# A change to a kernel

A Trainium2 kernel in raw Bass. Each change is traced through the code before it is run; then its result is given, and at the end why.

## The inputs

The reference program's inputs, by name, type and shape:

~~~text
x: float32 [625, 512]
src: int32 [20625]
dst: int32 [20625]
L0_gnn_t0: float32 [1]
L0_gnn_mw1_0: float32 [512, 1024]
L0_gnn_mb1_0: float32 [1024]
L0_gnn_mlg_0: float32 [1024]
L0_gnn_mlb_0: float32 [1024]
L0_gnn_mw2_0: float32 [1024, 512]
L0_gnn_mb2_0: float32 [512]
L0_gnn_t1: float32 [1]
L0_gnn_mw1_1: float32 [512, 1024]
L0_gnn_mb1_1: float32 [1024]
L0_gnn_mlg_1: float32 [1024]
L0_gnn_mlb_1: float32 [1024]
L0_gnn_mw2_1: float32 [1024, 512]
L0_gnn_mb2_1: float32 [512]
L0_gnn_t2: float32 [1]
L0_gnn_mw1_2: float32 [512, 1024]
L0_gnn_mb1_2: float32 [1024]
L0_gnn_mlg_2: float32 [1024]
L0_gnn_mlb_2: float32 [1024]
L0_gnn_mw2_2: float32 [1024, 512]
L0_gnn_mb2_2: float32 [512]
L0_gnn_lng_1: float32 [512]
L0_gnn_lnb_1: float32 [512]
L0_gnn_lng_2: float32 [512]
L0_gnn_lnb_2: float32 [512]
L0_gnn_cw: float32 [1536, 512]
L0_gnn_cb: float32 [512]
L0_mix_Wq: float32 [512, 512]
L0_mix_bq: float32 [512]
L0_mix_Wk: float32 [512, 512]
L0_mix_bk: float32 [512]
L0_mix_Wv: float32 [512, 512]
L0_mix_bv: float32 [512]
L0_mix_Wp: float32 [512, 512]
L0_mix_bp: float32 [512]
L0_mix_gamma_q: float32 [1]
L0_mix_beta_q: float32 [1]
L0_mix_gamma_k: float32 [1]
L0_mix_beta_k: float32 [1]
L0_mix_qG1: float32 [64, 64]
L0_mix_qG2: float32 [64, 64]
L0_mix_kG1: float32 [64, 64]
L0_mix_kG2: float32 [64, 64]
L0_ffn_router_w: float32 [64, 512]
L0_ffn_bias: float32 [64]
L0_ffn_shared_w_gate: float32 [2, 256, 512]
L0_ffn_shared_w_up: float32 [2, 256, 512]
L0_ffn_shared_w_down: float32 [2, 512, 256]
L0_ffn_w_gate: float32 [64, 256, 512]
L0_ffn_w_up: float32 [64, 256, 512]
L0_ffn_w_down: float32 [64, 512, 256]
~~~

## The kernel

This version passes the check below. Parts that the changes do not touch are left out, as marked.

~~~python
from contextlib import ExitStack
import concourse.bass as bass
from concourse import mybir
F32 = mybir.dt.float32
F32R = mybir.dt.float32r
BF16 = mybir.dt.bfloat16
F16 = mybir.dt.float16
I32 = mybir.dt.int32
ACT = mybir.ActivationFunctionType
ALU = mybir.AluOpType
AX = mybir.AxisListType
RMAX = bass.bass_isa.ReduceOp.max
N = 625
T = 125
NT = N // T
D = 512
H = 1024
P = 128
KD = D // P
KH = H // P
TP = N + 1
HALVES = [(0, 314), (314, 312)]
NL = 3
# ... lines 24 to 27 left out
E = 64
F = 256
TOPK = 6
CAP = int(N * TOPK * 2.0 / E)
# ... lines 32 to 37 left out
NW = 63
LIFT = 40.0
AGG_BANK = [0, 2, 6, 0, 2]
COL_LG, COL_LB, COL_BQ, COL_BK, COL_S = 0, 24, 48, 52, 56
def gps_kernel(nc, x, src, dst, cols, rows, w1, w2, cw, wmix, gmix, router, rbias, shared, experts, out):
    xn2 = nc.dram_tensor("xn2_scratch", (N, D), F32, kind="Internal").ap()
    slot_dram = nc.dram_tensor("slot_scratch", (E * CAP, 4), I32, kind="Internal").ap()
    yrow = nc.dram_tensor("yrow_scratch", (N * TOPK, D), F32, kind="Internal").ap()
    with ExitStack() as ctx:
        base = [16512]
        def sb(name, shape, dt, at=None):
            size = {F32: 4, F32R: 4, I32: 4, BF16: 2, F16: 2}[dt]
            for s in shape[1:]:
                size *= s
            if at is None:
                at = base[0]
                base[0] += -(-size // 32) * 32
                assert base[0] <= 229344, (name, base[0])
            return nc.alloc_sbuf_tensor_at(name, shape, dt, offset=at)
        sems = {}
        def S(name):
            if name not in sems:
                sems[name] = ctx.enter_context(nc.semaphore(name))
            return sems[name]
        RG_WORDS = 5008 + 8192 + 4096 + 10240 + 6250
        rg_at = base[0]
        RG = sb("split_operands", [P, RG_WORDS], F32R)
# ... lines 65 to 84 left out
        W1 = pair(o_w1, KD, H)
# ... lines 86 to 100 left out
        RW = sb("router_weights", [P, KD, E], F32, at=rg_at + 4 * o_at)
# ... lines 102 to 104 left out
        RING = [sb(f"expert_weights{r}", [P, WE], F32, at=rg_at + 4 * (17296 + r * WE)) for r in range(UNROLL)]
        XO = sb("x_out", [T, NT, D], F32)
        XC = sb("x_cur", [T, NT, D], F32)
        fg_at = base[0]
        FG = sb("work", [P, 13312], F32)
        def fg(o, *dims, p=P):
            n = 1
            for q in dims:
                n *= q
            v = FG[0:p, o:o + n]
            if len(dims) == 2:
                v = v.rearrange("p (a b) -> p a b", a=dims[0])
            if len(dims) == 3:
                v = v.rearrange("p (a b c) -> p a b c", a=dims[0], b=dims[1])
            return v
        HN = fg(0, NT, D, p=T)
        STG = [fg(2560 + 2048 * i, 2048) for i in range(2)]
        BC1 = fg(6656, H, p=T)
        BC2, BCG, BCB = [fg(7680 + 512 * i, D, p=T) for i in range(3)]
        YY = [fg(9216 + 1024 * i, H, p=T) for i in range(2)]
        RR = fg(11264, 8 * T)
        EE = [fg(11264 + 512 * i, D, p=T) for i in range(2)]
# ... lines 127 to 132 stand in the diff
        iota_i = fg(2560, N + 1, p=T).bitcast(I32)
        los, his = [fg(NT * CH * i, NT, CH, p=1) for i in range(2)]
        gidx = fg(3200, 2, CH, p=1)
        gsteps = fg(1800, NT, NG, p=1)
        gidx_i = fg(3540, CH, p=1).bitcast(I32)
        iota_h = FG[0:T, 3720:3720 + 313].bitcast(F16)
        member = FG[0:T, 4040:4040 + 413].bitcast(BF16)
        srcf = fg(4460, 2 * CH, p=T)
        dstrel = fg(4800, NT, 2 * CH, p=T)
        one_hot_src = FG[0:T, 6656:6656 + G * 313].bitcast(BF16).rearrange("p (g n) -> p g n", g=G)
        one_hot_dst = FG[0:T, 8224:8224 + G * 63].bitcast(BF16).rearrange("p (g n) -> p g n", g=G)
        srci = fg(8544, CH, p=T).bitcast(I32)
        dsti = fg(8712, CH, p=T).bitcast(I32)
        ge = fg(8880, CH, p=T)
        adj = fg(9216, 2, N, p=T)
        zero_b = FG[0:T, 10600:10856].bitcast(BF16)
        LOG, PRB, MSK, KRK, POS, GAT = [fg(320 * i, NT, E, p=T) for i in range(6)]
        ADR = fg(2560, NT, E, p=T)
        BYK = fg(2880, NT, TOPK, E, p=T)
        PAY = fg(4800, NT, TOPK, 4, p=T).bitcast(I32)
        adr_f = fg(4920, NT, TOPK, p=T)
        adr_i = fg(4950, NT, TOPK, p=T).bitcast(I32)
        eoff_i = fg(4980, E, p=T).bitcast(I32)
        eoff = fg(5044, E, p=T)
        MSKB = FG[0:T, 5120:5120 + 160].bitcast(BF16).rearrange("p (t e) -> p t e", t=NT)
        GR = fg(6656, 3, NT * E, p=T)
        RBC = fg(7640, E, p=T)
        SIL = [fg(7720 + 256 * i, F, p=P) for i in range(2)]
        HG = [fg(8232 + 256 * i, F, p=P) for i in range(2)]
        HTF = [fg(8744 + 256 * i, 2 * CAP) for i in range(2)]
        XE = [fg(9256 + 480 * i, KD * CAP) for i in range(2)]
        XG = [fg(10216 + 512 * i, D, p=CAP) for i in range(4)]
        OS = [fg(0 + 512 * i, D, p=CAP) for i in range(4)]
        YL = [rg(TOPK * D * i, TOPK, D, p=T).bitcast(F32) for i in range(NT)]
        ysum = fg(9216, D, p=T)
        ones_f = fg(12288, P, p=T)
        ident = sb("ident", [P, P], F32)
        colp = sb("colp", [P, NW], F32)
# ... lines 171 to 176 stand in the diff
        st_m = sb("st_m", [T, 2, 6], F32)
        mv_m = sb("mv_m", [T, 4], F32)
        st_o = sb("st_o", [T, 1, 6], F32)
        mv_o = sb("mv_o", [T, 4], F32)
        zmx = sb("zmx", [T, NT + 3], F32)
        lohi = sb("lohi", [1, 2, NT], F32)
        lohi_i = sb("lohi_i", [1, 2, NT], I32)
        tri = sb("tri", [T, T], BF16)
        ones_b = sb("ones_b", [T, P], BF16)
        slots = sb("slots", [CAP, E, 4], I32)
        tok_c = sb("tok_c", [CAP, UNROLL], I32)
        row_c = sb("row_c", [CAP, UNROLL], I32)
        r8 = sb("r8", [T, NT, 8], F32)
        rsm = sb("rsm", [T, 4, NT], F32)
        rden = sb("rden", [T, 8], F32)
        ps = ctx.enter_context(nc.psum_tensor("ps", [P, 8, 512], F32))
        pe, dve, act, pool, sp = nc.tensor, nc.vector, nc.scalar, nc.gpsimd, nc.sync
        def f(ap):
            return ap.bitcast(F32)
        def mm3(o, a, b, start, stop):
            pe.matmul(o, a[1], b[0], start=start, stop=False)
            pe.matmul(o, a[0], b[1], start=False, stop=False)
# ... lines 199 to 216 left out
        def v1(ins):
            vstep[0] += 1
            ins.then_inc(S("vector_step"), 1)
            dve.wait_ge(S("vector_step"), vstep[0])
# ... lines 221 to 226 left out
        def g1(ins):
            gstep[0] += 1
            ins.then_inc(S("pool_step"), 1)
            pool.wait_ge(S("pool_step"), gstep[0])
# ... lines 231 to 242 left out
        for L in range(NL):
# ... lines 244 to 247 left out
            for k in range(2):
                piece(f"w2_{L}{k}", w2v[L][:, 4 * k:4 * k + 4, :], sub(W2, A_, cut(4 * k, 4), A_), ("agg_ps", NT * (L + 1)))
# ... lines 250 to 252 left out
            piece(f"sd{s}", shared[s, :, KD * 2 * F:WE].rearrange("p (k n) -> p k n", k=2), SD[s], gone)
        order = {n: i for i, (n, _, _, _) in enumerate(plan)}
        def staged(i):
            parts = plan[i][2][0]
            n = 1
            for q in parts.shape[1:]:
                n *= q
            v = STG[i % 2][:, 0:n]
            return v.rearrange("p (k n) -> p k n", k=parts.shape[1])
        def split_hi(name):
            i = order[name]
            act.wait_ge(S(f"stage_in{i % 2}"), 16 * (i // 2 + 1) + (16 if i >= order["g"] and i % 2 == order["g"] % 2 else 0))
            free = plan[i][3]
            if free:
                act.wait_ge(S(free[0]), free[1])
            act.activation(plan[i][2][0], staged(i), ACT.Copy).then_inc(S("weight_hi"), 1)
        def split_lo(name):
            i = order[name]
            dve.wait_ge(S("weight_hi"), i + 1)
            dve.tensor_tensor(plan[i][2][1], staged(i), f(plan[i][2][0]), ALU.subtract).then_inc(S("weight_lo"), 1)
        def weights(name):
            pe.wait_ge(S("weight_lo"), order[name] + 1)
        block = ctx.enter_context(nc.Block())
# ... lines 276 to 285 stand in the diff
                    sp.wait_ge(S("weight_lo"), i - 1)
                if name == "g":
                    sp.wait_ge(S("stage_zero"), 1)
                    gv = staged(i)
                    sp.dma_start(gv[0:64, :, 0:64], gmix.rearrange("g p n -> p g n")).then_inc(S(f"stage_in{i % 2}"), 16)
                    sp.dma_start(gv[64:128, :, 64:128], gmix.rearrange("g p n -> p g n")).then_inc(S(f"stage_in{i % 2}"), 16)
                else:
                    sp.dma_start(staged(i), plan[i][1]).then_inc(S(f"stage_in{i % 2}"), 16)
            for n in ("wv", "wk"):
                load(n)
            sp.dma_start(srci, src).then_inc(S("edges_in"), 16)
            sp.dma_start(dsti, dst).then_inc(S("edges_in"), 16)
            for n in ("g", "wq", "wp"):
# ... lines 299 to 309 stand in the diff
                if L:
                    sp.wait_ge(S("x_next"), NT * L)
                sp.dma_start(BC1, rows[r:r + H].partition_broadcast(T)).then_inc(S("rows_in"), 16)
                sp.dma_start(BC2, rows[r + H:r + H + D].partition_broadcast(T)).then_inc(S("rows_in"), 16)
                r += H + D
                if L:
                    sp.dma_start(BCG, rows[r:r + D].partition_broadcast(T)).then_inc(S("rows_in"), 16)
                    sp.dma_start(BCB, rows[r + D:r + 2 * D].partition_broadcast(T)).then_inc(S("rows_in"), 16)
                    r += 2 * D
                for n in (f"w1_{L}0", f"w1_{L}1", f"cw_{L}", f"w2_{L}0", f"w2_{L}1"):
                    load(n)
            sp.wait_ge(S("agg_ps"), NT * NL)
            sp.dma_start(RW[:], router.rearrange("(k p) n -> p k n", p=P)).then_inc(S("rw_in"), 16)
            load("sg0")
            load("sd0")
            sp.wait_ge(S("x_next"), NT * NL)
            sp.dma_start(RBC, rbias.partition_broadcast(T)).then_inc(S("rbias_in"), 16)
            load("sg1")
            load("sd1")
            sp.wait_ge(S("fin_norm"), NT)
            sp.dma_start(xn2.rearrange("(t p) f -> p t f", p=T), XC[:]).then_inc(S("xn2_out"), 16)
            sp.wait_ge(S("w2_ps"), NT * NL)
            def load_expert(e, r):
                sp.dma_start(RING[r][:], experts[e].rearrange("a p n -> (a p) n")).then_inc(S(f"ring_in{r}"), 16)
            for r in range(UNROLL):
                if r == UNROLL - 1:
                    sp.wait_ge(S("router_ps"), NT)
                load_expert(cut(r, 1), r)
            sp.wait_ge(S("slots_out"), 16 * NT * TOPK)
            sp.dma_start(slots[:], slots_view).then_inc(S("tables"), 16)
            with sp.Fori(1, E // UNROLL) as i:
                for r in range(UNROLL):
                    sp.wait_ge(S("o_ps"), UNROLL * i + r - 3)
                    load_expert(bass.ds(UNROLL * i + r, 1), r)
            for r in range(UNROLL):
                sp.wait_ge(S(f"y_out{r}"), 16 * (E // UNROLL))
            for t in range(NT):
                sp.dma_start(YL[t], yrow[750 * t:750 * (t + 1), :].rearrange("(p a) n -> p a n", p=T)).then_inc(S(f"y_in{t}"), 16)
            for t in range(NT):
                sp.wait_ge(S("y_sum"), t + 1)
                sp.dma_start(out[T * t:T * (t + 1), :], XO[:, t, :]).then_inc(S("out_done"), 16)
            sp.wait_ge(S("out_done"), 16 * NT)
        @block.gpsimd
        def _(eng):
            g1(pool.memset(ident[:], 0.0))
# ... lines 355 to 360 stand in the diff
            pool.memset(f(XT[1][:, :, N:TP]), 0.0)
            pool.memset(f(KV[0]), 0.0)
            pool.memset(f(KV[1]), 0.0).then_inc(S("pool_consts"), 1)
            g1(pool.memset(tri[:], 1.0))
            pool.affine_select(out=tri[:], in_=tri[:], compare_op=ALU.is_gt, fill=0.0, base=0,
                               pattern=[[1, T]], channel_multiplier=-1)
            pool.memset(ones_b[:], 1.0).then_inc(S("pool_consts"), 1)
            def rsqrt(o, i, n, wait, value, done):
                pool.wait_ge(S(wait), value)
                pool.tensor_tensor(o, i, mhalf[:, 0:n], ALU.pow).then_inc(S(done), 1)
            rsqrt(rstd[:], mv[:, :, 1], NT, "in_var", 1, "in_rstd")
# ... lines 372 to 378 stand in the diff
            for t in range(NT):
                pool.wait_ge(S("v_hi"), t + 1)
                pool.tensor_tensor(VV[1][:, t, :], MT[t % 2][0:T, :], f(VV[0][:, t, :]), ALU.subtract).then_inc(S("v_lo"), 1)
            pool.wait_ge(S("weight_lo"), order["wp"] + 1)
            pool.iota(iota_i, pattern=[[1, N + 1]], base=0, channel_multiplier=0).then_inc(S("iota"), 1)
            pool.iota(gidx_i, pattern=[[1, CH]], base=0, channel_multiplier=0).then_inc(S("iota"), 1)
            for L in range(NL):
                pool.wait_ge(S("zmax"), L + 1)
                pool.partition_all_reduce(zmx[:, NT + 1:NT + 2], zmx[:, NT:NT + 1], T, RMAX).then_inc(S("zmax_all"), 1)
# ... lines 388 to 393 stand in the diff
                    mlp_rstd(i + 2)
                    if L:
                        rsqrt(mv_o[:, 2:3], mv_o[:, 1:2], 1, "out_var", NT * (L - 1) + i + 1, "out_rstd")
            pool.wait_ge(S("x_next"), NT * NL)
            rsqrt(rstd[:], mv[:, :, 1], NT, "fin_var", 1, "fin_rstd")
            pool.wait_ge(S("weight_lo"), order["sd1"] + 1)
            pool.iota(PAY[:, :, :, 0], pattern=[[T, NT], [0, TOPK]], base=0, channel_multiplier=1)
            pool.iota(PAY[:, :, :, 1], pattern=[[T * TOPK, NT], [1, TOPK]], base=0, channel_multiplier=TOPK)
            pool.iota(eoff_i, pattern=[[CAP, E]], base=0, channel_multiplier=0).then_inc(S("iota"), 1)
            pool.wait_ge(S("r_lo"), 2 * NT * NL)
# ... lines 404 to 410 stand in the diff
            for t in range(NT):
# ... lines 412 to 418 stand in the diff
            pool.tensor_copy(tok_c[:].unsqueeze(2), slots[:, 0:UNROLL, 0:1]).then_inc(S("tok_col"), UNROLL)
            last_token = pool.to_reg(N - 1)
            last_row = pool.to_reg(N * TOPK - 1)
            def gather(n, r):
                pool.wait_ge(S("tok_col"), n + 1)
                pool.sem_inc(S("pool_turns"), 1)
                pool.indirect_dma_start(XG[r], None, xn2, bass.IndirectOffsetOnAxis(ap=tok_c[:, cut(r, 1)], axis=0),
                                        bounds_check=last_token, oob_is_err=False).then_inc(S(f"xg_in{r}"), 16)
            def scatter(n, r):
                pool.wait_ge(S("scaled"), n + 1)
                pool.sem_inc(S("pool_turns"), 1)
                pool.indirect_dma_start(yrow, bass.IndirectOffsetOnAxis(ap=row_c[:, cut(r, 1)], axis=0), OS[r], None,
                                        bounds_check=last_row, oob_is_err=False).then_inc(S(f"y_out{r}"), 16)
            for e in range(UNROLL):
                gather(e, e)
            for e in range(UNROLL):
                gather(e + UNROLL, e)
                scatter(e, e)
            with pool.Fori(1, E // UNROLL - 1) as i:
                for r in range(UNROLL):
                    e = UNROLL * i + r
                    gather(e + UNROLL, r)
                    scatter(e, r)
            for r in range(UNROLL):
                scatter(E - UNROLL + r, r)
        @block.scalar
        def _(eng):
            def tr_hi(which):
                for t in range(NT):
                    act.wait_ge(S(which + "_tr"), t + 1)
                    act.activation(XT[0][:, :, cut(t * T, T)], ps[:, t % 2, 0:KD * T].rearrange("p (k n) -> p k n", k=KD),
                                   ACT.Copy).then_inc(S(which + "_hi"), 1)
            split_hi("wv")
            tr_hi("in")
            split_hi("wk")
            for t in range(NT):
                act.wait_ge(S("v_sb"), t + 1)
# ... lines 456 to 462 stand in the diff
                c, h = divmod(u % 8, 2)
                n0, nn = HALVES[h]
                act.wait_ge(S("kt_ps"), u + 1)
                if u >= 2:
                    act.wait_ge(S("kt_lo"), u - 1)
                act.activation(MT2[u % 2][:, 0:nn], ps[:, 4 + u % 2, 0:nn], ACT.Identity,
                               bias=gb[:, cut((0 if q else 4) + c, 1)],
                               scale=colp[:, cut(COL_S + (0 if q else 2), 1)]).then_inc(S("kt_sb"), 1)
                act.wait_ge(S("kt_sb"), u + 1)
                if u == 8:
                    act.wait_ge(S("pk_ps"), NT)
                act.activation(KT[0][:, c, cut(n0, nn)], MT2[u % 2][:, 0:nn], ACT.Copy).then_inc(S("kt_hi"), 1)
            for u in range(8):
                proj(u)
                if u == 3:
                    split_hi("wq")
            split_hi("wp")
            act.wait_ge(S("v_lo"), NT)
            def pk_scale(t):
                act.wait_ge(S("pk_ps"), t + 1)
                if t >= 2:
                    act.wait_ge(S("pk_lo"), t - 1)
# ... lines 485 to 535 left out
            for L in range(NL):
                act.wait_ge(S("zmax_neg"), L + 1)
                for t in range(NT + 1):
                    n = NT * L + t
                    if t < NT:
                        if t >= 2:
                            act.wait_ge(S("e_lo"), n - 1)
                        act.activation(EE[t % 2], HN[:, t, :], ACT.Exp, scale=colp[0:T, cut(COL_S + 4 + L, 1)],
# ... lines 544 to 552 left out
                def h_hi(i):
                    act.wait_ge(S("h_tr"), NT * L + i + 1)
# ... lines 555 to 564 left out
                for i in range(NT + 1):
                    n = NT * L + i
                    if i < NT:
# ... lines 568 to 570 left out
                        for k in range(KH):
                            last = act.activation(RR[:, cut(k * T, T)], ps[:, 2 + k // 4, cut((k % 4) * T, T)], ACT.Relu,
                                                  bias=colp[:, cut(COL_LB + 8 * L + k, 1)], scale=colp[:, cut(COL_LG + 8 * L + k, 1)])
# ... lines 574 to 621 left out
            def scale(e, col, r):
                act.wait_ge(S("o_ps"), e + 1)
                act.wait_ge(S("row_col"), e + 1)
                act.activation(OS[r], ps[0:CAP, 6 + r % 2, 0:D], ACT.Copy,
                               scale=f(slots[:, col, 2:3]).rearrange("p a b -> p (a b)")).then_inc(S("scaled"), 1)
# ... lines 627 to 647 left out
        def _(eng):
            def row_stats(var, rs, norm):
# ... lines 650 to 655 left out
                    last = dve.bn_aggr(mv[:, t, :], stats[:, t, 0, :])
                v1(last)
                dve.tensor_scalar(mv[:, :, 1], mv[:, :, 1], 1e-5, None, ALU.add).then_inc(S(var), 1)
                dve.wait_ge(S(rs), 1)
                for t in range(NT):
                    dve.tensor_scalar(XC[:, t, :], XO[:, t, :], mv[:, t, 0:1], rstd[:, cut(t, 1)],
                                      ALU.subtract, ALU.mult).then_inc(S(norm), 1)
            def tr_lo(which):
                for t in range(NT):
                    dve.wait_ge(S(which + "_hi"), t + 1)
                    dve.tensor_tensor(XT[1][:, :, cut(t * T, T)], ps[:, t % 2, 0:KD * T].rearrange("p (k n) -> p k n", k=KD),
                                      f(XT[0][:, :, cut(t * T, T)]), ALU.subtract).then_inc(S(which + "_lo"), 1)
            def message(L, t):
                v1(dve.tensor_scalar(HN[:, t, :], XC[:, t, :], 0.0, 1e-7, ALU.max, ALU.add))
                v1(dve.tensor_scalar(LN2, HN[:, t, :], colp[0:T, cut(COL_S + 4 + L, 1)], -3.0e38, ALU.mult, ALU.max,
                                     accum_out=zmx[:, cut(t, 1)]))
                if t == NT - 1:
                    dve.tensor_reduce(zmx[:, NT:NT + 1], zmx[:, 0:NT], axis=AX.X, op=ALU.max).then_inc(S("zmax"), 1)
            v1(dve.memset(ones_f, 1.0))
            dve.tensor_copy(ones_r[:], ones_f).then_inc(S("vector_consts"), 1)
            dve.wait_ge(S("x_in"), 16)
            row_stats("in_var", "in_rstd", "in_norm")
# ... lines 678 to 688 stand in the diff
                    dve.wait_ge(S("v_lo"), t - 1)
                dve.tensor_tensor(MT[t % 2][0:T, :], ps[0:T, 2 + t % 2, :], BC1[:, 0:D], ALU.add).then_inc(S("v_sb"), 1)
                if t == 1:
                    split_lo("g")
            def proj_lo(u):
                c, h = divmod(u % 8, 2)
                n0, nn = HALVES[h]
                dve.wait_ge(S("kt_hi"), u + 1)
                dve.tensor_tensor(KT[1][:, c, cut(n0, nn)], MT2[u % 2][:, 0:nn], f(KT[0][:, c, cut(n0, nn)]),
                                  ALU.subtract).then_inc(S("kt_lo"), 1)
            for u in range(8):
                proj_lo(u)
                if u == 3:
                    split_lo("wq")
            def pk_mul(t):
                dve.wait_ge(S("pk_a"), t + 1)
                dve.tensor_tensor(by_pair(MT3[t % 2]), phi_k_banks(t)[:, :, 1, :], by_pair(MT[t % 2]), ALU.mult).then_inc(S("pk_ab"), 1)
            pk_mul(0)
            split_lo("wp")
            for t in range(NT):
                if t + 1 < NT:
                    pk_mul(t + 1)
# ... lines 711 to 715 left out
            v1(dve.tensor_scalar(gidx[:, 1, :], gidx[:, 0, :], 1.0, None, ALU.add))
            v1(dve.tensor_scalar(gidx[:, 0, :], gidx[:, 0, :], -FAR, None, ALU.add))
# ... lines 718 to 723 left out
            for j in range(1, NT):
                last = dve.tensor_scalar(dstrel[:, j, 0:CH], dstrel[:, 0, 0:CH], float(-T * j), None, ALU.add)
            v1(last)
            for j in range(NT):
                v1(dve.tensor_scalar(ge, dstrel[:, j, 0:CH], 0.0, None, ALU.is_ge))
                v1(dve.scalar_tensor_tensor(out=member[:, cut(j * CH, CH)], in0=dstrel[:, j, 0:CH], scalar=float(T), in1=ge,
                                            op0=ALU.is_lt, op1=ALU.mult))
# ... lines 731 to 738 left out
            for j in range(NT):
                b, q = (6, j) if j < 3 else (7, j - 3)
                for v, k in ((los, 0), (his, 1)):
                    last = dve.scalar_tensor_tensor(out=v[:, j, :], in0=ps[0:1, b, cut(q * CH, CH)], scalar=0.5, in1=gidx[:, k, :],
                                                    op0=ALU.is_gt, op1=ALU.mult)
# ... lines 744 to 746 left out
            v1(dve.tensor_scalar(lohi[:, 0, :], lohi[:, 0, :], FAR, float(CH - 1), ALU.add, ALU.min))
            v1(dve.tensor_tensor(lohi[:, 1, :], lohi[:, 1, :], lohi[:, 0, :], ALU.subtract))
            for j in range(NT):
                last = dve.tensor_scalar(gsteps[:, j, :], gidx[:, 1, 0:NG], float(G), None, ALU.mult)
            v1(last)
            v1(dve.tensor_tensor(gsteps, gsteps, lohi[:, 1, :].unsqueeze(2).to_broadcast([1, NT, NG]), ALU.is_lt))
            v1(dve.tensor_reduce(lohi[:, 1, :], gsteps, axis=AX.X, op=ALU.add))
            v1(dve.tensor_scalar(lohi[:, 1, :], lohi[:, 1, :], 1.0, None, ALU.add))
# ... lines 755 to 760 left out
            def pq_mul(u):
                nn = HALVES[u % 2][1]
                dve.wait_ge(S("pk_a"), PKU + u + 1)
                dve.tensor_tensor(MT3[u % 2][:, 0:nn], ps[:, 6 + u % 2, 0:nn], MT[u % 2][:, 0:nn], ALU.mult).then_inc(S("pk_ab"), 1)
# ... lines 765 to 773 left out
            def mix_add(t):
                dve.wait_ge(S("mix_out_ps"), t + 1)
                dve.wait_ge(S("x_rows"), t + 1)
                dve.tensor_tensor(XO[:, t, :], XO[:, t, :], ps[0:T, 2 + t % 2, :], ALU.add).then_inc(S("mix_out_add"), 1)
            for t in range(NT + 1):
                if t < NT:
# ... lines 780 to 782 left out
                    den = rden[:].rearrange("p (c h) -> p c h", c=KD)
                    v1(dve.tensor_scalar(den, dens[:, :, :, 0], 1e-6, None, ALU.add))
                    v1(dve.reciprocal(rden[:], rden[:]))
                    if t >= 2:
                        dve.wait_ge(S("attn_tr"), t - 1)
                    v1(dve.tensor_tensor(MT3[t % 2][0:T, :].rearrange("p (c h n) -> p c h n", c=KD, h=2), nums,
                                         den.unsqueeze(3).to_broadcast([T, KD, 2, 64]), ALU.mult))
# ... lines 790 to 797 left out
            dve.memset(zero_b, 0.0).then_inc(S("vector_consts"), 1)
# ... lines 799 to 814 left out
                    adj_low(j - 2)
            adj_low(NT - 2)
            adj_low(NT - 1)
            def cw_add(L, t):
                dve.wait_ge(S("cw_ps"), NT * L + t + 1)
                dve.tensor_tensor(XO[:, t, :], XO[:, t, :], ps[0:T, 7, :], ALU.add).then_inc(S("cw_add"), 1)
            for L in range(NL):
                dve.wait_ge(S("zmax_all"), L + 1)
                dve.tensor_scalar(zmx[:, NT + 2:NT + 3], zmx[:, NT + 1:NT + 2], -1.0, LIFT, ALU.mult, ALU.add).then_inc(S("zmax_neg"), 1)
                for t in range(NT + 1):
                    n = NT * L + t
                    if t < NT:
                        dve.wait_ge(S("exp"), n + 1)
                        if t >= 2:
                            dve.wait_ge(S("em_lo"), n - 1)
                        dve.tensor_tensor(EP[t % 2], EE[t % 2], HN[:, t, :], ALU.mult).then_inc(S("em"), 1)
                    if t >= 1:
                        dve.wait_ge(S("em_hi"), n)
                        dve.tensor_tensor(EM[1][:, t - 1, :], EP[(t - 1) % 2], f(EM[0][:, t - 1, :]), ALU.subtract).then_inc(S("em_lo"), 1)
                    if t < NT:
                        dve.wait_ge(S("e_hi"), n + 1)
                        dve.tensor_tensor(EX[1][:, t, :], EE[t % 2], f(EX[0][:, t, :]), ALU.subtract).then_inc(S("e_lo"), 1)
                if L:
# ... lines 838 to 849 stand in the diff
                    dve.tensor_tensor(HT[i % 2][1], ps[:, 4, 0:4 * T], f(HT[i % 2][0]), ALU.subtract).then_inc(S("ht_lo"), 1)
                def y_stats(i):
                    n = NT * L + i
                    dve.wait_ge(S("w1_ps"), n + 1)
# ... lines 854 to 860 stand in the diff
                    dve.bn_stats(st_m[:, 0, :], YY[i % 2][:, 0:D])
                    v1(dve.bn_stats(st_m[:, 1, :], YY[i % 2][:, D:H]))
                    if n >= 1:
                        dve.wait_ge(S("y_norm"), n)
                    v1(dve.bn_aggr(mv_m[:, 0:2], st_m[:].rearrange("p a b -> p (a b)")))
                    dve.tensor_scalar(mv_m[:, 1:2], mv_m[:, 1:2], 1e-5, None, ALU.add).then_inc(S("mlp_var"), 1)
                def y_scale(i):
                    dve.wait_ge(S("mlp_rstd"), NT * L + i + 1)
                    dve.scalar_tensor_tensor(out=mv_m[:, 3:4], in0=mv_m[:, 0:1], scalar=-1.0, in1=mv_m[:, 2:3],
                                             op0=ALU.mult, op1=ALU.mult).then_inc(S("mlp_nmr"), 1)
                def new_x(t):
                    dve.wait_ge(S("w2_ps"), NT * L + t + 1)
                    if L == 0:
                        v1(dve.tensor_tensor(XC[:, t, :], ps[0:T, 5, :], BC2, ALU.add))
                        dve.sem_inc(S("w2_sb"), 1)
                    else:
                        v1(dve.tensor_tensor(LN, ps[0:T, 5, :], BC2, ALU.add))
                        dve.sem_inc(S("w2_sb"), 1)
                        v1(dve.bn_stats(st_o[:, 0, :], LN))
                        v1(dve.bn_aggr(mv_o[:, 0:2], st_o[:, 0, :]))
                        dve.tensor_scalar(mv_o[:, 1:2], mv_o[:, 1:2], 1e-5, None, ALU.add).then_inc(S("out_var"), 1)
                        dve.wait_ge(S("out_rstd"), NT * (L - 1) + t + 1)
                        v1(dve.scalar_tensor_tensor(out=LN, in0=LN, scalar=mv_o[:, 0:1], in1=BCG, op0=ALU.subtract, op1=ALU.mult))
                        v1(dve.scalar_tensor_tensor(out=LN2, in0=LN, scalar=mv_o[:, 2:3], in1=BCB, op0=ALU.mult, op1=ALU.add))
                        v1(dve.scalar_tensor_tensor(out=XC[:, t, :], in0=LN2, scalar=0.0, in1=XC[:, t, :], op0=ALU.max, op1=ALU.add))
# ... lines 886 to 898 stand in the diff
                h_lo(2)
                split_lo(f"w2_{L}0")
                y_scale(0)
                y_stats(1)
                split_lo(f"w2_{L}1")
                y_scale(1)
                for i in range(NT + 1):
                    n = NT * L + i
                    if i < NT:
                        for h in range(2):
                            dve.wait_ge(S("r_hi"), 2 * n + h + 1)
                            dve.tensor_tensor(RT[1][:, cut(500 * h, 500)], RR[:, cut(500 * h, 500)], f(RT[0][:, cut(500 * h, 500)]),
                                              ALU.subtract).then_inc(S("r_lo"), 1)
                    if i + 3 < NT:
                        h_lo(i + 3)
                    if i + 2 < NT:
                        y_stats(i + 2)
                    if i >= 1:
                        dve.wait_ge(S("xi_hi"), n)
                        dve.tensor_tensor(XI[1], ps[:, 6, 0:4 * T], f(XI[0]), ALU.subtract).then_inc(S("xi_lo"), 1)
                    if i + 2 < NT:
                        y_scale(i + 2)
# ... lines 921 to 927 left out
            def shared_add(t):
                dve.wait_ge(S("shared_ps"), t + 1)
                dve.scalar_tensor_tensor(out=XO[:, t, :], in0=ps[0:T, 7, :], scalar=0.5, in1=XO[:, t, :],
                                         op0=ALU.mult, op1=ALU.add).then_inc(S("shared_add"), 1)
# ... lines 932 to 934 left out
            def shared_step(n):
# ... lines 936 to 942 left out
                dve.tensor_tensor(HG[n % 2][0:T, :], ps[0:T, 2 + n % 2, F:2 * F], SIL[n % 2][0:T, :], ALU.mult).then_inc(S("hg"), 1)
# ... lines 944 to 948 left out
            for t in range(NT):
                dve.wait_ge(S("router_ps"), t + 1)
                v1(dve.tensor_tensor(LOG[:, t, :], ps[0:T, 2 + t % 2, 0:E], RBC, ALU.add))
                dve.sem_inc(S("log_sb"), 1)
                v1(dve.tensor_reduce(rsm[:, 0, cut(t, 1)], LOG[:, t, :], axis=AX.X, op=ALU.max))
                dve.tensor_scalar(rsm[:, 0, cut(t, 1)], rsm[:, 0, cut(t, 1)], -1.0, None, ALU.mult).then_inc(S("log_max"), 1)
            dve.wait_ge(S("log_exp"), NT)
            v1(dve.reciprocal(rsm[:, 2, :], rsm[:, 1, :]))
            for t in range(NT):
                last = dve.tensor_scalar(PRB[:, t, :], PRB[:, t, :], rsm[:, 2, cut(t, 1)], None, ALU.mult)
# ... lines 959 to 962 left out
            v1(dve.tensor_reduce(rsm[:, 3, :], r8[:, :, 0:TOPK], axis=AX.X, op=ALU.add))
            v1(dve.tensor_scalar(rsm[:, 3, :], rsm[:, 3, :], 1e-9, None, ALU.add))
            v1(dve.reciprocal(rsm[:, 3, :], rsm[:, 3, :]))
            v1(dve.memset(r8[:, :, TOPK:8], -5.0))
# ... lines 967 to 971 left out
            for t in range(NT):
                last = dve.scalar_tensor_tensor(out=GAT[:, t, :], in0=PRB[:, t, :], scalar=rsm[:, 3, cut(t, 1)], in1=MSK[:, t, :],
                                                op0=ALU.mult, op1=ALU.mult)
# ... lines 975 to 977 left out
            for t in range(NT):
                last = dve.tensor_tensor_scan(KRK[:, t, :], GR[:, 2, 0:E], MSK[:, t, :], 0.0, ALU.mult, ALU.add)
# ... lines 980 to 983 left out
            v1(dve.scalar_tensor_tensor(out=KRK, in0=MSK, scalar=-FAR, in1=KRK, op0=ALU.mult, op1=ALU.add))
            dve.wait_ge(S("pos_ps"), 1)
            v1(dve.tensor_copy(POS, ps[0:T, 4, 0:NT * E].rearrange("p (t e) -> p t e", t=NT)))
            dve.tensor_scalar(LOG, POS, float(CAP), SKIP, ALU.is_ge, ALU.mult)
            v1(dve.tensor_tensor(ADR, POS, eoff.unsqueeze(1).to_broadcast([T, NT, E]), ALU.add))
            v1(dve.tensor_tensor(ADR, ADR, LOG, ALU.add))
            for k in range(TOPK):
                last = dve.scalar_tensor_tensor(out=BYK[:, :, k, :], in0=KRK, scalar=k - FAR, in1=ADR, op0=ALU.is_equal, op1=ALU.mult)
            v1(last)
            shared_step(1)
            v1(dve.tensor_reduce(adr_f, BYK, axis=AX.X, op=ALU.add))
            dve.tensor_copy(adr_i, adr_f)
            for k in range(TOPK):
                last = dve.scalar_tensor_tensor(out=BYK[:, :, k, :], in0=KRK, scalar=k - FAR, in1=GAT, op0=ALU.is_equal, op1=ALU.mult)
            v1(last)
            shared_step(2)
            dve.tensor_reduce(f(PAY[:, :, :, 2]), BYK, axis=AX.X, op=ALU.add).then_inc(S("choices"), 1)
# ... lines 1001 to 1007 left out
            def gated(e, col, ahead, r, turn):
                dve.wait_ge(S("silu"), NSH + e + 1)
                if ahead is not None:
                    dve.tensor_copy(tok_c[:, cut(r, 1)].unsqueeze(2), slots[:, ahead, 0:1]).then_inc(S("tok_col"), 1)
                dve.wait_ge(S("ht_ps"), NSH + e - 1)
                dve.tensor_tensor(HG[r % 2][0:CAP, :], ps[0:CAP, 2 + r % 2, F:2 * F], SIL[r % 2][0:CAP, :], ALU.mult).then_inc(S("hg"), 1)
                after(f"y_out{r}", 16 * turn)
                dve.tensor_copy(row_c[:, cut(r, 1)].unsqueeze(2), slots[:, col, 1:2]).then_inc(S("row_col"), 1)
# ... lines 1016 to 1028 left out
            for t in range(NT):
# ... lines 1030 to 1032 left out
                v1(dve.tensor_reduce(ysum, YL[t].rearrange("p a n -> p n a"), axis=AX.X, op=ALU.add))
                dve.tensor_tensor(XO[:, t, :], XO[:, t, :], ysum, ALU.add).then_inc(S("y_sum"), 1)
        @block.tensor
        def _(eng):
            def tr_x(norm, which):
                for t in range(NT):
# ... lines 1039 to 1041 left out
                    for k in range(KD):
                        last = pe.transpose(ps[:, t % 2, cut(k * T, T)], XC[:, t, cut(k * P, P)], ident[0:T, 0:T])
# ... lines 1044 to 1151 left out
            for j in range(NT):
# ... lines 1153 to 1155 left out
                for h, s0, sn in parts:
                    last = pe.matmul(ps[0:T, 2 * (j % 2) + h, 0:sn], zero_b[:, 0:T], zero_b[:, 0:sn], start=True, stop=False)
# ... lines 1158 to 1165 left out
                for h, s0, sn in parts:
                    last = pe.matmul(ps[0:T, 2 * (j % 2) + h, 0:sn], zero_b[:, 0:T], zero_b[:, 0:sn], start=False, stop=True)
# ... lines 1168 to 1172 left out
            for L in range(NL):
                def aggregate(d, s):
                    b = AGG_BANK[d]
# ... lines 1176 to 1178 left out
                    if s == NT - 1:
                        last.then_inc(S("agg_ps"), 1)
                def h_tr(i):
                    n = NT * L + i
                    pe.wait_ge(S("h"), n + 1)
                    if n >= 1:
                        pe.wait_ge(S("ht_lo"), n)
                    for k in range(KD):
                        last = pe.transpose(ps[:, 4, cut(k * T, T)], HN[:, i, cut(k * P, P)], ident[0:T, 0:T])
                    last.then_inc(S("h_tr"), 1)
                def times_w1(i):
                    n = NT * L + i
                    pe.wait_ge(S("ht_lo"), n + 1)
                    if i:
                        pe.wait_ge(S("y_sb"), n)
                    else:
                        pe.wait_ge(S("h"), NT * L + 4)
                    for b in range(2):
                        for k in range(KD):
                            last = mm3(ps[0:T, b, :], sub(HT[i % 2], A_, cut(k * T, T)), sub(W1, A_, k, cut(b * D, D)), k == 0, k == KD - 1)
                    last.then_inc(S("w1_ps"), 1)
                if L:
                    pe.wait_ge(S("relu"), 2 * NT * L)
                for s in range(NT):
                    pe.wait_ge(S("e_lo"), NT * L + s + 1)
                    pe.wait_ge(S("em_lo"), NT * L + s + 1)
                    for d in range(2):
                        aggregate(d, s)
                if L:
# ... lines 1208 to 1218 stand in the diff
                times_w1(1)
                pe.wait_ge(S("h"), NT * (L + 1))
                for i in range(NT + 1):
                    n = NT * L + i
                    if i < NT:
                        pe.wait_ge(S("y_norm"), n + 1)
                        if n >= 1:
                            pe.wait_ge(S("relu"), 2 * n)
                        for k in range(KH):
                            last = pe.transpose(ps[:, 2 + k // 4, cut((k % 4) * T, T)], YY[i % 2][:, cut(k * P, P)], ident[0:T, 0:T])
                        last.then_inc(S("y_tr"), 1)
                    if i + 2 < NT:
                        times_w1(i + 2)
                    if i + 3 < NT:
                        h_tr(i + 3)
                    if i >= 1:
                        m = n - 1
                        pe.wait_ge(S("x_next"), m + 1)
                        if m >= 1:
                            pe.wait_ge(S("xi_lo"), m)
                        for k in range(KD):
                            last = pe.transpose(ps[:, 6, cut(k * T, T)], XC[:, i - 1, cut(k * P, P)], ident[0:T, 0:T])
# ... lines 1241 to 1359 left out
def kernel(**inputs):
# ... lines 1361 to 1374 left out
    cols = np.concatenate([column(gn(f"mlg_{L}")) for L in range(NL)] + [column(gn(f"mlb_{L}")) for L in range(NL)]
                          + [column(mx("bq")), column(mx("bk"))] + [np.broadcast_to(s, (P, 1)) for s in scalars], axis=1)
    rows = [mx("bv"), mx("bp"), gn("cb"), gn("mb1_0"), gn("mb2_0")]
    for L in range(1, NL):
        rows += [gn(f"mb1_{L}"), gn(f"mb2_{L}"), gn(f"lng_{L}"), gn(f"lnb_{L}")]
    ins = {
        "x": g["x"], "src": g["src"].reshape(CH, T).T, "dst": g["dst"].reshape(CH, T).T,
        "cols": cols, "rows": np.concatenate(rows),
# ... lines 1383 to 1398 left out
~~~

## The check

Each version is built for the chip and then run in the instruction-level simulator with its race detector on. The run must end, and the outputs must be finite and agree with the reference within bounds. A version can fail by a data race, a semaphore race, a deadlock, NaN or inf, wrong values, a read of memory that it has not written, or a refusal by the build. The simulator fills memory that was never written with NaN and refuses most reads of bytes that still belong to an earlier tile. The race detector takes semaphore waits and drains, with what follows from them, as order. Queue order serves between TensorE's matmuls and transposes, except in the row-tile case below; on another engine it does not order a compute instruction's write after an earlier compute instruction's read, whatever the distance. It also counts as data races, when nothing orders them, two engines on one PSUM bank and 32-partition quadrant, reads included; two matmuls from different row tiles of one tiling mode into one bank and quadrant; and two Pool instructions in which different Q7 cores both read or both write the same 16 partitions, the cores being counted from each operand's start partition. A wait on an engine's compute instruction covers its earlier compute instructions. Most reads of SBUF or PSUM bytes last written under another tensor's name are refused, padding included.

## Change 1, to the kernel above

~~~diff
--- before.py
+++ after.py
@@ -127,6 +127,7 @@
         EP = [fg(12288 + 512 * i, D, p=T) for i in range(2)]
         LN = fg(12288, D, p=T)
         LN2 = fg(12800, D, p=T)
+        DEN = [fg(11264 + 512 * i, D, p=T) for i in range(2)]
         MT = [fg(9216 + 1024 * i, 512) for i in range(2)]
         MT2 = [fg(9728 + 1024 * i, 512) for i in range(2)]
         MT3 = [fg(11264 + 512 * i, 512) for i in range(2)]
@@ -171,6 +172,7 @@
         ones_r = sb("ones_r", [T, P], F32R)
         gb = sb("gb", [P, 8], F32)
         mhalf = sb("mhalf", [T, NT], F32)
+        mone = sb("mone", [T, 1], F32)
         stats = sb("stats", [T, NT, 2, 6], F32)
         mv = sb("mv", [T, NT, 2], F32)
         rstd = sb("rstd", [T, NT], F32)
@@ -276,10 +278,10 @@
         @block.sync
         def _(eng):
             sp.dma_start(XO[:], x.rearrange("(t p) f -> p t f", p=T)).then_inc(S("x_in"), 16)
-            sp.dma_start(colp[:], cols).then_inc(S("cols_in"), 16)
-            sp.dma_start(BC1[:, 0:D], rows[0:D].partition_broadcast(T)).then_inc(S("mixrow_in"), 16)
-            sp.dma_start(BC1[:, D:H], rows[D:2 * D].partition_broadcast(T)).then_inc(S("mixrow_in"), 16)
-            sp.dma_start(BC2, rows[2 * D:3 * D].partition_broadcast(T)).then_inc(S("mixrow_in"), 16)
+            sp.dma_start(colp[:], cols).then_inc(S("first_rows_in"), 16)
+            sp.dma_start(BC1[:, 0:D], rows[0:D].partition_broadcast(T)).then_inc(S("first_rows_in"), 16)
+            sp.dma_start(BC1[:, D:H], rows[D:2 * D].partition_broadcast(T)).then_inc(S("first_rows_in"), 16)
+            sp.dma_start(BC2, rows[2 * D:3 * D].partition_broadcast(T)).then_inc(S("first_rows_in"), 16)
             def load(name):
                 i = order[name]
                 if i >= 2:
@@ -299,11 +301,11 @@
                 load(n)
             slots_view = slot_dram.rearrange("(e s) c -> s e c", s=CAP)
             sp.wait_ge(S("slots_empty"), 1)
-            sp.dma_start(slots_view, slots[:]).then_inc(S("slots_clear"), 16)
+            sp.dma_start(slots_view, slots[:]).then_inc(S("scratch_clear"), 16)
             sp.wait_ge(S("vector_consts"), 2)
             for q in range(NT):
                 sp.dma_start(yrow[750 * q:750 * (q + 1), :].rearrange("(p a) (h n) -> p (a h) n", p=T, h=2),
-                             zero_b.bitcast(F32).unsqueeze(1).to_broadcast([T, 2 * TOPK, D // 2])).then_inc(S("y_zero"), 16)
+                             zero_b.bitcast(F32).unsqueeze(1).to_broadcast([T, 2 * TOPK, D // 2])).then_inc(S("scratch_clear"), 16)
             sp.wait_ge(S("adj_lo"), NT)
             r = 3 * D
             for L in range(NL):
@@ -355,6 +357,7 @@
             pool.affine_select(out=ident[:], in_=ident[:], compare_op=ALU.not_equal, fill=1.0, base=0,
                                pattern=[[-1, P]], channel_multiplier=1).then_inc(S("pool_consts"), 1)
             g1(pool.memset(mhalf[:], -0.5))
+            g1(pool.memset(mone[:], -1.0))
             g1(pool.memset(slots[:], int(SKIP)))
             pool.memset(slots[:, :, 2:3], 0).then_inc(S("slots_empty"), 1)
             pool.memset(f(XT[0][:, :, N:TP]), 0.0)
@@ -372,7 +375,7 @@
             pool.wait_ge(S("weight_lo"), 1)
             pool.memset(STG[order["g"] % 2][:, 0:4 * P], 0.0).then_inc(S("stage_zero"), 1)
             pool.wait_ge(S("in_norm"), NT)
-            pool.wait_ge(S("mixrow_in"), 48)
+            pool.wait_ge(S("first_rows_in"), 64)
             for t in range(NT):
                 g1(pool.tensor_tensor(XO[:, t, :], XO[:, t, :], BC1[:, D:H], ALU.add))
                 pool.tensor_tensor(XO[:, t, :], XO[:, t, :], BC2, ALU.add).then_inc(S("x_rows"), 1)
@@ -388,6 +391,9 @@
                 def mlp_rstd(i):
                     if i < NT:
                         rsqrt(mv_m[:, 2:3], mv_m[:, 1:2], 1, "mlp_var", NT * L + i + 1, "mlp_rstd")
+                for d in range(NT):
+                    pool.wait_ge(S("den"), NT * L + d + 1)
+                    pool.tensor_tensor(DEN[d % 2], DEN[d % 2], mone[:].to_broadcast([T, D]), ALU.pow).then_inc(S("den_rcp"), 1)
                 mlp_rstd(0)
                 mlp_rstd(1)
                 for i in range(NT):
@@ -404,7 +410,7 @@
             for r in range(UNROLL):
                 last = pool.memset(XG[r], 0.0)
             last.then_inc(S("xg_zero"), 1)
-            pool.wait_ge(S("slots_clear"), 16)
+            pool.wait_ge(S("scratch_clear"), 16 * (NT + 1))
             pool.wait_ge(S("choices"), 1)
             pool.wait_ge(S("iota"), 3)
             last_slot = pool.to_reg(E * CAP - 1)
@@ -412,7 +418,6 @@
                 for k in range(TOPK):
                     pool.indirect_dma_start(slot_dram, bass.IndirectOffsetOnAxis(ap=adr_i[:, t, k:k + 1], axis=0), PAY[:, t, k, :], None,
                                             bounds_check=last_slot, oob_is_err=False).then_inc(S("slots_out"), 16)
-            pool.wait_ge(S("y_zero"), 16 * NT)
             pool.wait_ge(S("xg_zero"), 1)
             pool.wait_ge(S("xn2_out"), 16)
             pool.wait_ge(S("tables"), 16)
@@ -456,7 +461,7 @@
                 act.activation(VV[0][:, t, :], MT[t % 2][0:T, :], ACT.Copy).then_inc(S("v_hi"), 1)
                 if t == 1:
                     split_hi("g")
-            act.wait_ge(S("cols_in"), 16)
+            act.wait_ge(S("first_rows_in"), 64)
             act.wait_ge(S("gb"), 1)
             def proj(u):
                 q = u >= 8
@@ -678,11 +683,11 @@
             split_lo("wv")
             tr_lo("in")
             split_lo("wk")
-            dve.wait_ge(S("cols_in"), 16)
+            dve.wait_ge(S("first_rows_in"), 64)
             dve.tensor_scalar(gb[:, 0:4], colp[:, COL_BQ:COL_BQ + 4], colp[:, COL_S:COL_S + 1], colp[:, COL_S + 1:COL_S + 2], ALU.mult, ALU.add)
             dve.tensor_scalar(gb[:, 4:8], colp[:, COL_BK:COL_BK + 4], colp[:, COL_S + 2:COL_S + 3], colp[:, COL_S + 3:COL_S + 4],
                               ALU.mult, ALU.add).then_inc(S("gb"), 1)
-            dve.wait_ge(S("mixrow_in"), 48)
+            dve.wait_ge(S("first_rows_in"), 64)
             for t in range(NT):
                 dve.wait_ge(S("v_ps"), t + 1)
                 if t >= 2:
@@ -838,12 +843,12 @@
                     cw_add(L - 1, NT - 1)
                 split_lo(f"w1_{L}0")
                 split_lo(f"w1_{L}1")
+                def den(d):
+                    dve.wait_ge(S("agg_ps"), NT * L + d + 1)
+                    dve.tensor_scalar(DEN[d % 2], ps[0:T, AGG_BANK[d], :], 1e-37, None, ALU.max).then_inc(S("den"), 1)
                 def new_h(d):
-                    b = AGG_BANK[d]
-                    dve.wait_ge(S("agg_ps"), NT * L + d + 1)
-                    v1(dve.tensor_scalar(LN, ps[0:T, b, :], 1e-37, None, ALU.max))
-                    v1(dve.reciprocal(LN, LN))
-                    v1(dve.tensor_tensor(LN2, ps[0:T, b + 1, :], LN, ALU.mult))
+                    dve.wait_ge(S("den_rcp"), NT * L + d + 1)
+                    v1(dve.tensor_tensor(LN2, ps[0:T, AGG_BANK[d] + 1, :], DEN[d % 2], ALU.mult))
                     dve.tensor_tensor(HN[:, d, :], LN2, XC[:, d, :], ALU.add).then_inc(S("h"), 1)
                 def h_lo(i):
                     dve.wait_ge(S("ht_hi"), NT * L + i + 1)
@@ -854,7 +859,7 @@
                     if n >= 2:
                         dve.wait_ge(S("y_tr"), n - 1)
                     if n == 1:
-                        dve.wait_ge(S("y_zero"), 16 * NT)
+                        dve.wait_ge(S("scratch_clear"), 16 * (NT + 1))
                     v1(dve.tensor_tensor(YY[i % 2].rearrange("p (a b) -> p a b", a=2), ps[0:T, 0:2, :],
                                          BC1.rearrange("p (a b) -> p a b", a=2), ALU.add))
                     dve.sem_inc(S("y_sb"), 1)
@@ -886,13 +891,18 @@
                     dve.sem_inc(S("x_next"), 1)
                     if L + 1 < NL:
                         message(L + 1, t)
+                den(0)
+                den(1)
                 new_h(0)
                 new_h(1)
+                den(2)
                 split_lo(f"cw_{L}")
+                h_lo(0)
                 new_h(2)
+                den(3)
+                h_lo(1)
                 new_h(3)
-                h_lo(0)
-                h_lo(1)
+                den(4)
                 new_h(4)
                 dve.wait_ge(S("rows_in"), 32 + 64 * L)
                 y_stats(0)
@@ -1208,11 +1218,10 @@
                     pe.wait_ge(S("cw_add"), NT * L)
                 for d in range(2, NT):
                     if d >= 3:
+                        h_tr(d - 3)
                         pe.wait_ge(S("h"), NT * L + d - 2)
                     for s in range(NT):
                         aggregate(d, s)
-                h_tr(0)
-                h_tr(1)
                 weights(f"w1_{L}1")
                 times_w1(0)
                 h_tr(2)
~~~

### Trace

1. Hunks in order.
- `DEN` added: two [125, 512] F32 buffers at FG words 11264 and 11776, the words of `EE` (and `RR`, `MT3`).
- `mone` [T, 1] added, 32 bytes or fewer.
- SP: `cols_in` and `mixrow_in` become `first_rows_in`, four DMAs.
- SP: `slots_clear` and `y_zero` become `scratch_clear`, 1 + 5 DMAs.
- Pool: memset of `mone`; wait `first_rows_in` 64; a `DEN` power loop of five trips per layer, incrementing `den_rcp`; wait `scratch_clear` 96; the separate `y_zero` wait removed.
- ACT: waits 64 on `first_rows_in`.
- DVE: the same wait twice; `new_h` split into `den` and `new_h`; `y_stats` waits `scratch_clear` 96; call order rearranged, with `h_lo(0)` and `h_lo(1)` earlier.
- PE: `h_tr(0)` and `h_tr(1)` move inside the `d` loop at d = 3 and 4.

2. Can the merged DMA semaphores be met by different increments? `first_rows_in` receives 4 x 16 = 64, and every printed wait asks 64. That value needs all increments of all four DMAs. The Trainium skill's DMA page warns about intermediate values, and none is used. `scratch_clear` receives 16 + 5 x 16 = 96; both waits ask `16 * (NT + 1)` = 96, again the total. Both merges hold. Left-out lines could still name an old semaphore, but that is not visible.

3. Could the wider waits hang? The five `yrow` clears wait on `vector_consts` 2, reached by the `zero_b` memset long before the MLP layers. `y_stats` at n = 1 comes after that on DVE. Pool's slot scatter comes after all layers. No cycle.

4. `mone` is written under `g1` on Pool before any use, and Pool alone reads it. The power operands are F32 in SBUF, so Pool touches no PSUM. `mhalf` is already an exponent operand of the same `ALU.pow`; here a step-0 free dimension repeats one value. Inputs are at least 1e-37, so the power -1 is at most 1e37, finite in fp32. All operands start at partition 0, so each Q7 core stays on its own 16 partitions.

5. Does `den(0)` overwrite `EE[0]` too early? PE waits `e_lo` and `em_lo` at `NT * L + s + 1` for s up to 4 before the last aggregate, which raises `agg_ps`. `den(0)` does `dve.wait_ge(S("agg_ps"), NT * L + 1)`. The DVE reads of `EE` for `EP` and `EX[1]` are therefore complete, through `em_lo` and `e_lo`. The ACT read that makes `EX[0]` raised `e_hi` before that. Ordered.

6. Does `RR` overwrite `DEN` early? ACT's ReLU follows `y_tr`, which follows `y_norm`, which needs the DVE statistics of `y_stats(0)`/`y_scale(0)`. Those come after `new_h(4)`, and a wait on a DVE instruction covers its earlier ones. The last `DEN` reads are finished.

7. `DEN` ring, L = 0. `den(0)` writes slot 0 and `den(1)` slot 1; Pool takes them at `den` 1 and 2 and raises `den_rcp` 1 and 2. `new_h(0)` waits `den_rcp` 1 and reads slot 0 inside `v1`. `new_h(1)` waits 2 and reads slot 1 inside `v1`. `den(2)` rewrites slot 0: the slot's reader completed through `vector_step`. `den(3)` on slot 1 follows the `v1` of `new_h(1)`; `den(4)` on slot 0 follows the `v1` of `new_h(2)`. The ring is sound.

8. What of `LN2`, which has only one copy? `new_h(d)` is now:
`v1(dve.tensor_tensor(LN2, ps[...], DEN[d % 2], ALU.mult))`
`dve.tensor_tensor(HN[:, d, :], LN2, XC[:, d, :], ALU.add).then_inc(S("h"), 1)`
The read of `LN2` by the add has no wait behind it. The next call writes `LN2` again. Before the change, the next call began with `v1(... LN ...)` and `v1(dve.reciprocal(LN, LN))`. The wait on either of those step increments covered the earlier add, so the next write of `LN2` was ordered. Both removed waits lay between read and write.

9. Walk the pairs. For new_h(0) to new_h(1), the queue has: mult 0, `vector_step` wait, add 0 (reads `LN2`, raises `h` to 1), `wait_ge den_rcp 2`, mult 1 (writes `LN2`). Does `den_rcp` 2 imply add 0? Pool raises it after `den` 2, and `den` 2 is raised by `den(1)`, which was issued before `new_h(0)`. It says nothing about add 0. Pool itself does not wait on `h` in that loop. The `v1` wait inside `new_h(1)` comes after the write. No other DVE wait stands between. `agg_ps` for d = 1 was consumed in `den(1)`, and PE's wait on `h` 1 comes only at d = 3. Nothing orders add 0's read with mult 1's write.

10. Does queue order close it? The check says that outside TensorE queue order does not order a compute instruction's write after an earlier compute instruction's read. The DVE page of the Trainium skill calls DRAIN a start-to-start gap and no visibility fence. Both instructions cover `LN2`, words 12800 to 13311 on 125 partitions, so the overlap is complete.

11. The other pairs: new_h(1) to new_h(2) has `den(2)` issued after add 1; `den_rcp` 3 follows `den` 3, which covers add 1. `den(3)` and `den(4)` likewise cover adds 2 and 3. Only the first pair is open, in each of the three layers. The step 7 result concerns `DEN` and stands.

12. PE and deadlock. d = 2 aggregates into banks 6 and 7, then d = 3 does `h_tr(0)` (`h` 1), waits `h` 1 and uses banks 0 and 1. d = 4 does `h_tr(1)`, needing `ht_lo` 1 from `h_lo(0)`, which stands before `new_h(2)` and needs only `h_tr(0)` and ACT. `h_lo(1)` needs `h_tr(1)`, which follows aggregate 3. `den(4)` needs aggregate 4, behind `h` 2. Nothing printed cycles. `h_tr` writes bank 4, apart from the aggregate banks. ACT's `h_hi` placement, and whether `HT` shares words with `EX`/`EM`, are in left-out lines.

13. Weighing: the merged semaphores, the `DEN` ring and the `EE`/`RR` reuse close. The `LN2` write in `new_h(1)` against the read in `new_h(0)` is unordered on every schedule, first at L = 0, and the values would probably still be right. The forecast is a data race in SBUF reported by the detector.

Verdict before the run: it fails with a data race (chance of passing: 5 in 100).

### Result

The version failed with a data race.

~~~text
RaceCondition: Single-core race (core 0)
WRITE(work_57) without proper synchronization with prior op READ(work_57) which is DVE instruction #547, but this WRITE is only synchronized with DVE instructions through #546.
Prior Instruction I-2430 : DVE TensorTensor wait:S[vector_step]>=53 out=[dt.float32@work_57_set:[[13312, 125], [1, 512]]] in=[dt.float32@work_57_set+12800:[[13312, 125], [1, 512]], dt.float32@x_cur_56_set:[[2560, 125], [1, 512]]] op=AluOpType.add  update:S[h]++1
Current Instruction I-2432 : DVE TensorTensor wait:S[den_rcp]>=2 out=[dt.float32@work_57_set+12800:[[13312, 125], [1, 512]]] in=[dt.float32@ps_set+1536:[[4096, 125], [1, 512]], dt.float32@work_57_set+11776:[[13312, 125], [1, 512]]] op=AluOpType.mult  update:S[vector_step]++1
~~~

## Trying a fix

Step 9 found this: I-2430, DVE #547, is add 0 reading `LN2` (12800); I-2432 is mult 1 rewriting it after `den_rcp` 2, ordered only through #546. A wait on `h` supplies the order and keeps `den(1)` ahead of `new_h(0)`.

~~~diff
--- before.py
+++ after.py
@@ -848,4 +848,6 @@
                     dve.tensor_scalar(DEN[d % 2], ps[0:T, AGG_BANK[d], :], 1e-37, None, ALU.max).then_inc(S("den"), 1)
                 def new_h(d):
+                    if d:
+                        dve.wait_ge(S("h"), NT * L + d)
                     dve.wait_ge(S("den_rcp"), NT * L + d + 1)
                     v1(dve.tensor_tensor(LN2, ps[0:T, AGG_BANK[d] + 1, :], DEN[d % 2], ALU.mult))
~~~

The wait for `NT * L + d` on `h` counts the preceding add, so its `LN2` read ends before the next mult in every layer. That add is earlier on DVE and needs nothing later, so no cycle arises; the increments not counted come after the wait. The remaining risk is a second fault behind the first: the earlier `h_tr` and `h_lo` calls depend on left-out ACT order and `HT` placement. A pass is likely. Chance of passing: 85 in 100.

The patched version passed the check.

The pass confirms that the wait on `h` cures the race, and it brought neither deadlock nor an exposed second fault; the patched version was not run on a chip. Only the mult of d = 1 gains order: for d = 2 to 4, `den_rcp` already covers the preceding add. The rest of the change stays. No run tested its other hunks alone.

## Why change 1 failed

The deciding rule is the check's: off TensorE, queue order does not order a compute instruction's write after an earlier compute instruction's read. `LN2` is one buffer used by each call of `new_h`, so a wait or a drain that covers the earlier read, directly or through what follows from it, must stand before its next write.

In the passing kernel, the waited `v1(dve.tensor_scalar(LN, ...))` and `v1(dve.reciprocal(LN, LN))` stood there and covered the earlier add.

Whether a chip would be harmed is unclear: the Vector page of the Trainium skill measures a stale read after a write without a semaphore, which is the other direction.

The trace in hindsight. The forecast before the first run was right, and steps 8 and 9 decided it. The message confirms the pair for L = 0; the failing run stopped there and did not reach the other two layers. The recounts of steps 2 and 11 hold. Step 5's `EE` read by ACT, step 6's `y_norm` link and step 12's `h_hi` order and `HT` placement rested partly on left-out lines. The patched version keeps all of them and passes, so for the check those doubts are settled, as are deadlock and the merged semaphores. Step 13's "probably still be right" was not tested on its own.

To carry over. When a change removes waited steps, check every buffer those waits protected: some wait or drain before the next write must trace back to the last read, or to a compute instruction or drain issued after it on the same engine, and here `den_rcp` 2 does not.
